# A change to a kernel

A Trainium2 kernel in raw Bass. Each change is traced through the code before it is run; then its result is given, and at the end why.

## The inputs

From the reference program:

~~~python
kernel_name = 'mk_hybrid_d1_jaxref_r4_30c344'
~~~

The reference program's inputs, by name, type and shape:

~~~text
L0_attn_a_x: float32 [16, 1024, 256]
L0_attn_a_log_Lam_real: float32 [64]
L0_attn_a_Lam_imag: float32 [64]
L0_attn_a_B_real: float32 [64, 256]
L0_attn_a_B_imag: float32 [64, 256]
L0_attn_a_C_real: float32 [256, 64]
L0_attn_a_C_imag: float32 [256, 64]
L0_attn_a_D: float32 [256]
L0_attn_a_log_dt: float32 [1]
L0_attn_a_W_out: float32 [256, 256]
L0_attn_a_b_out: float32 [256]
L0_attn_b_Wqkv: float32 [256, 768]
L0_attn_b_bqkv: float32 [768]
L0_attn_b_Wproj: float32 [256, 256]
L0_attn_b_bproj: float32 [256]
L0_ffn_cn_w1: float32 [256, 256]
L0_ffn_cn_b1: float32 [256]
L0_ffn_cn_w2: float32 [256, 128]
L0_ffn_cn_b2: float32 [128]
L0_ffn_cn_w3: float32 [128, 64]
L0_ffn_cn_b3: float32 [64]
L0_ffn_cn_w4: float32 [64, 1]
L0_ffn_cn_b4: float32 [1]
L0_ffn_gc_w1: float32 [256, 128]
L0_ffn_gc_b1: float32 [128]
L0_ffn_gc_w2: float32 [128, 64]
L0_ffn_gc_b2: float32 [64]
L0_ffn_gc_w3: float32 [64, 1]
L0_ffn_gc_b3: float32 [1]
L0_ffn_adaptive_range: float32 [1]
~~~

## The kernel

This version passes the check below. Parts that the changes do not touch are left out, as marked.

~~~python
from contextlib import ExitStack
import numpy as np
import concourse.bass as bass
from concourse import mybir
F32 = mybir.dt.float32
BF16 = mybir.dt.bfloat16
F32R = mybir.dt.float32r
I32 = mybir.dt.int32
ALU = mybir.AluOpType
ACT = mybir.ActivationFunctionType
AX = mybir.AxisListType
P = 128
D = 256
KT = D // P
L = 1024
CH = 512
TT = CH // P
NCH = L // CH
# ... lines 19 to 21 left out
class Chain:
    def __init__(self, eng, sem):
        self.eng, self.sem, self.n = eng, sem, 0
    def __call__(self, instruction):
        self.n += 1
        instruction.then_inc(self.sem, 1)
        self.eng.wait_ge(self.sem, self.n)
def make_identities(nc, sem, identf, identb):
    identity_zero, identity_one = sem("identity_zero"), sem("identity_one")
# ... lines 31 to 40 left out
def ssm_phase(nc, sem, identf, x, x1, log_lam, lam_imag, b_real, b_imag, c_real, c_imag, d_skip, log_dt,
              w_out, b_out, next_loads):
    N = log_lam.shape[0]
    n_chunks = x.shape[0] * NCH
# ... lines 45 to 48 left out
    with ExitStack() as ctx:
        def sb(name, shape, dt=F32):
            return ctx.enter_context(nc.sbuf_tensor("ssm_" + name, shape, dt))
        cos_t, sin_t = sb("cos", [P, L]), sb("sin", [P, L])
# ... lines 53 to 55 left out
        out_cos_w = sb("out_cos_w", [P, D])
        out_sin_w = sb("out_sin_w", [P, D])
# ... lines 58 to 64 left out
        xnT, xnT_lo = [[sb(f"{n}{k}", [P, KT, CH], F32R) for k in range(2)] for n in ("xnT", "xnT_lo")]
        y = [sb(f"y{k}", [P, TT, D]) for k in range(2)]
        stats = [sb(f"stats{k}", [P, TT, 6]) for k in range(2)]
        moments = [sb(f"moments{k}", [P, TT, 2]) for k in range(2)]
        rstd = [sb(f"rstd{k}", [P, TT]) for k in range(2)]
        var_eps = [sb(f"var_eps{k}", [P, TT]) for k in range(2)]
        carrier = sb("carrier", [1, 1])
        minus_half, eps = sb("minus_half", [P, TT]), sb("eps", [P, TT])
        u_cos, u_sin, u = sb("u_cos", [P, CH]), sb("u_sin", [P, CH]), sb("u", [P, CH])
# ... lines 74 to 86 stand in the diff
            pool.wait_ge(eps_added, n + 1)
            if old:
                pool.wait_ge(xn_ready, n - 1)
            nc.gpsimd.tensor_tensor(rstd[k][:, :], var_eps[k][:, :], minus_half[:, :], ALU.pow).then_inc(rstd_ready, 1)
        def normalise(dve, n, it, k, old):
            dve.wait_ge(x_loaded[k], 16 * it + 16)
# ... lines 93 to 102 left out
        def scale(dve, n, k, old):
# ... lines 104 to 106 left out
            for t in range(TT):
                last = nc.vector.tensor_scalar(xn[k][:, t, :], xt[k][:, t, :], moments[k][:, t, 0:1],
                                               rstd[k][:, t:t + 1], ALU.subtract, ALU.mult)
            last.then_inc(xn_ready, 1)
        def low(dve, n, k):
            for f in range(KT):
                dve.wait_ge(xnT_ready, KT * n + f + 1)
                nc.vector.tensor_tensor(xnT_lo[k][:, f, :], turned_ps[:, f, :], xnT[k][:, f, :],
                                        ALU.subtract).then_inc(xnT_lo_ready, 1)
        def evacuate(act, n, k, old):
            act.wait_ge(turned, KT * n + 1)
            if old:
                act.wait_ge(out_ready, n - 1)
            for f in range(KT):
                if f:
                    act.wait_ge(turned, KT * n + f + 1)
                nc.scalar.activation(xnT[k][:, f, :], turned_ps[:, f, :], ACT.Copy).then_inc(xnT_ready, 1)
# ... lines 124 to 132 left out
        with ExitStack() as pre:
            def sbp(name, shape, dt=F32):
                return pre.enter_context(nc.sbuf_tensor("ssm_pre_" + name, shape, dt))
# ... lines 136 to 150 left out
            names = ("columns_loaded", "loaded", "pool_step", "column_step", "dt_ready", "decay_ready", "bst_scaled", "w_turned",
                     "weights_step", "w_evacuated", "out_w_ready", "angle_ready", "cos_angle_ready",
                     "table_done", "steps_ready")
            (columns_loaded, loaded, pool_step, column_step, dt_ready, decay_ready, bst_scaled, w_turned, weights_step,
             w_evacuated, out_w_ready, angle_ready, cos_angle_ready, table_done, steps_ready) = [
                 sem("ssm_pre_" + n) for n in names]
# ... lines 157 to 172 left out
            with nc.Block() as block:
# ... lines 174 to 183 left out
                def _(pool):
                    step = Chain(pool, pool_step)
                    nc.gpsimd.memset(eps[:, :], EPS).then_inc(const_ready, 1)
                    nc.gpsimd.memset(minus_half[:, :], -0.5).then_inc(const_ready, 1)
# ... lines 188 to 195 left out
                    step(nc.gpsimd.tensor_scalar(col[:, 6:7], col[:, 5:6], -1.0, 0.0, ALU.mult, ALU.add))
                    nc.gpsimd.tensor_tensor(decay[:, :], euler[:, :], col[:, 6:7], ALU.pow).then_inc(decay_ready, 1)
                    pool.wait_ge(decay_ready, 1)
                    pool.wait_ge(const_ready, 2)
                    rstds(pool, 0, 0, False)
                @block.vector
                def _(dve):
# ... lines 203 to 212 left out
                    for i in range(3):
                        step(v.tensor_copy(bits[:, i:i + 1], rest))
                        step(v.tensor_copy(col[:, 8 + i:9 + i], bits[:, i:i + 1]))
                        step(v.tensor_tensor(col[:, 12 + i:13 + i], rest, col[:, 8 + i:9 + i], ALU.subtract))
# ... lines 217 to 220 left out
                    for i, (part, c) in enumerate(products):
                        step(v.tensor_scalar(col[:, 18:19], col[:, 8 + part:9 + part], c, None, ALU.mult))
                        step(v.tensor_scalar(col[:, 19:20], col[:, 18:19], ROUND, ROUND, ALU.add, ALU.subtract))
                        step(v.tensor_tensor(col[:, 20:21], col[:, 18:19], col[:, 19:20], ALU.subtract))
                        step(v.tensor_tensor(col[:, 21 + i:22 + i], col[:, total:total + 1], col[:, 20:21], ALU.add))
                        total = 21 + i
                    whole = col[:, total:total + 1]
                    step(v.tensor_scalar(col[:, 28:29], whole, ROUND, ROUND, ALU.add, ALU.subtract))
                    step(v.tensor_tensor(col[:, 29:30], whole, col[:, 28:29], ALU.subtract))
                    step(v.tensor_scalar(col[:, 30:31], col[:, 29:30], ROUND / 4096, ROUND / 4096, ALU.add, ALU.subtract))
                    step(v.tensor_tensor(col[:, 31:32], col[:, 29:30], col[:, 30:31], ALU.subtract))
# ... lines 232 to 238 left out
                    def fraction(dst, src):
                        step(v.tensor_scalar(tmp[:, :], src, ROUND, ROUND, ALU.add, ALU.subtract))
                        step(v.tensor_tensor(dst, src, tmp[:, :], ALU.subtract))
# ... lines 242 to 244 left out
                    step(v.scalar_tensor_tensor(out=ang[:, :], in0=steps[:, :], scalar=col[:, 31:32], in1=ang[:, :],
                                                op0=ALU.mult, op1=ALU.add))
                    step(v.tensor_scalar(tmp[:, :], ang[:, :], ROUND, ROUND, ALU.add, ALU.subtract))
                    v.tensor_tensor(ang[:, :], ang[:, :], tmp[:, :], ALU.subtract).then_inc(angle_ready, 1)
                    dve.wait_ge(w_turned, 1)
# ... lines 250 to 260 left out
                    step(v.tensor_scalar(steps[:, :], ang[:, :], 0.25, None, ALU.add))
                    step(v.tensor_scalar(tmp[:, :], steps[:, :], ROUND, ROUND, ALU.add, ALU.subtract))
                    v.tensor_tensor(steps[:, :], steps[:, :], tmp[:, :], ALU.subtract).then_inc(cos_angle_ready, 1)
                    low(dve, 0, 0)
                    dve.wait_ge(out_w_ready, 1)
                    weights = ((bu_parts, bu_w), (bu_turned_parts, bu_turned_w), (skip_parts, skip_w))
                    for parts, w in weights:
                        last = v.tensor_copy(parts[0][:, :, :], w[:, :, :])
                    step(last)
                    for parts, w in weights:
# ... lines 271 to 276 stand in the diff
                    act.wait_ge(angle_ready, 1)
                    nc.scalar.activation(sin_t[:, :], ang[:, :], ACT.Sin, scale=TWO_PI).then_inc(table_done, 1)
                    act.wait_ge(cos_angle_ready, 1)
                    nc.scalar.activation(cos_t[:, :], steps[:, :], ACT.Sin, scale=TWO_PI).then_inc(table_done, 1)
                    act.wait_ge(table_done, 2)
                @block.tensor
                def _(pe):
# ... lines 284 to 291 left out
                    last.then_inc(w_turned, 1)
# ... lines 293 to 295 left out
                    for m, lhs in enumerate((cl_cos, cl_sin)):
# ... lines 297 to 299 left out
        bu_ps = [ctx.enter_context(nc.psum_tensor(f"ssm_bu{k}", [P, 2, CH], F32)) for k in range(2)]
        out_ps = ctx.enter_context(nc.psum_tensor("ssm_out", [P, TT, D], F32))
        n_steps = n_chunks // 2
        with nc.Block() as block:
            @block.sync
            def _(sp):
                def load(n, k, old):
                    if old:
                        sp.wait_ge(xn_ready, n - 1)
                        sp.wait_ge(xb_ready, n - 1)
                    sp.dma_start(xt[k][:, :, :], xs[n]).then_inc(x_loaded[k], 16)
                def store(n, k):
                    sp.wait_ge(y_ready, n + 1)
# ... lines 313 to 320 left out
                for k in range(2):
                    sp.wait_ge(y_stored[k], 16 * 2)
                for dst, chunk, loaded in next_loads(x1s):
                    sp.dma_start(dst, chunk).then_inc(loaded, 16)
                for n in range(2 * (n_steps - 1) - 1, n_chunks):
                    store(n, n % 2)
                for k in range(2):
# ... lines 328 to 335 stand in the diff
                    if old:
                        pool.wait_ge(y_ready, n - 1)
                    nc.gpsimd.tensor_tensor(xb[k][:, :, :], xt[k][:, :, :],
                                            bias_row[:, :].unsqueeze(1).to_broadcast([P, TT, D]),
                                            ALU.add).then_inc(xb_ready, 1)
                residual_bias(0, 0, 0, False)
                chunk(1, 0, 1, False)
# ... lines 343 to 357 stand in the diff
                                                 ALU.mult, ALU.add).then_inc(w_ready, 1)
# ... lines 359 to 366 stand in the diff
                    if old:
                        dve.wait_ge(y_stored[k], 16 * it)
                    nc.vector.tensor_tensor(y[k][:, :, :], out_ps[:, :, :], xb[k][:, :, :],
# ... lines 370 to 383 stand in the diff
                with dve.Fori(1, n_steps - 1) as it:
                    for k in range(2):
                        slot(2 * it + k, it, k, True, True)
                it = n_steps - 1
                slot(2 * it, it, 0, True, False)
# ... lines 389 to 398 stand in the diff
                    for f in range(KT):
                        pe.wait_ge(xnT_ready, KT * n + f + 1)
                        if old and f == 0:
                            pe.wait_ge(u_parts, n - 1)
                        for m, parts in enumerate((bu_parts, bu_turned_parts)):
                            for i in range(2):
                                pe.matmul(bu_ps[k][:, m, :], parts[i][:, f, :], xnT[k][:, f, :],
                                          start=(f == 0 and i == 0), stop=False)
                    for f in range(KT):
                        pe.wait_ge(xnT_lo_ready, KT * n + f + 1)
                        for m, parts in enumerate((bu_parts, bu_turned_parts)):
                            last = pe.matmul(bu_ps[k][:, m, :], parts[0][:, f, :], xnT_lo[k][:, f, :],
                                             start=False, stop=(f == KT - 1))
                    last.then_inc(bu_ready, 1)
# ... lines 413 to 424 stand in the diff
                project(0, 0, False)
                def slot(n, k, first, old):
                    turn(pe, n + 1, 1 - k, False)
                    project(n + 1, 1 - k, old or k == 1)
                    out(n, k, first)
                slot(0, 0, True, False)
# ... lines 431 to 436 left out
def ffn_semaphores(sem):
    names = ("stats_done moments_done eps_added rstd_ready std_ready z0_ready "
# ... lines 439 to 441 left out
             "prod_ready a_two_ready prods_ready b_pos_ready a_std_ready base_ready y_ready").split()
    return ([sem(f"ffn_x_loaded{c}") for c in range(2 * NCH)], [sem(f"ffn_y_stored{c}") for c in range(2 * NCH)],
            [sem("ffn_" + n) for n in names])
def ffn_phase(nc, sem, shared, start, name, identf, x1, x2, cn, gc, adaptive_range, early=None):
    HALF, QUARTER = D // 2, D // 4
    CHAINS = 2 * NCH
# ... lines 448 to 455 left out
    with ExitStack() as ctx:
        def sb(n, shape, dt=F32):
            return ctx.enter_context(nc.sbuf_tensor(name + n, shape, dt))
        def psum(n, shape):
            return ctx.enter_context(nc.psum_tensor(name + n, shape, F32))
        def sems(names):
            return [sem(name + n) for n in names.split()]
# ... lines 463 to 482 left out
        zT_hi, zT_lo = sb("zT_hi", [P, KT, CH], F32R), sb("zT_lo", [P, KT, CH], F32R)
        zT_hi_other, zT_lo_other = sb("zT_hi_other", [P, KT, CH], F32R), sb("zT_lo_other", [P, KT, CH], F32R)
        h1 = [sb(f"h1_{k}", [P, KT, CH]) for k in range(2)]
        h2 = [sb(f"h2_{k}", [P, CH]) for k in range(2)]
        h3 = sb("h3", [P, CH])
# ... lines 488 to 503 left out
        zT_ps = psum("zTp", [P, CH])
        uv_ps = [psum(f"uvp{k}", [P, 2 * D]) for k in range(2)]
        turned_ps = psum("turned", [P, KT, CH])
# ... lines 507 to 509 left out
        (stats_done, moments_done, eps_added, rstd_ready, std_ready, z0_ready,
# ... lines 511 to 513 left out
         prod_ready, a_two_ready, prods_ready, b_pos_ready, a_std_ready, base_ready, y_ready) = counted
        w1_loaded, loaded, const_ready, weights_rounded, weights_ready, columns_ready = sems(
            "w1_loaded loaded const_ready weights_rounded weights_ready columns_ready")
# ... lines 517 to 542 left out
        with nc.Block() as block:
            @block.sync
            def _(sp):
# ... lines 546 to 548 left out
                def store(it, c):
                    sp.wait_ge(y_ready, CHAINS * it + c + 1)
                    sp.dma_start(ys[CHAINS * (it - start) + c], y[c][:, :, :]).then_inc(y_stored[c], 16)
                with nc.allow_non_contiguous_dma(reason="a few short columns, once"):
# ... lines 553 to 558 left out
                    sp.wait_ge(const_ready, 6)
# ... lines 560 to 563 left out
                def step(it, s, first, second_last, last):
                    more = not second_last
                    if not first:
                        store(it - 1, 0)
                        store(it - 1, 1)
                    if more:
                        load(it + 2, 0)
                        load(it + 2, 1)
                    if not first:
                        store(it - 1, 2)
                        store(it - 1, 3)
                    if more:
                        load(it + 2, 2)
                        load(it + 2, 3)
# ... lines 578 to 583 left out
            def _(pool):
                g = nc.gpsimd
                g.memset(eps[:, :], EPS).then_inc(const_ready, 1)
                g.memset(minus_half[:, :], -0.5).then_inc(const_ready, 1)
                g.memset(ones2[:, :, :], 1.0).then_inc(const_ready, 1)
                g.memset(minus_ones2[:, :, :], -1.0).then_inc(const_ready, 1)
                g.memset(w4[:, :], 0.0).then_inc(const_ready, 1)
                g.memset(base_ones[:, :], 1.0).then_inc(const_ready, 1)
                pool.wait_ge(const_ready, 6)
                def rstds(it, s, c):
                    n = CHAINS * it + c
                    pool.wait_ge(moments_done, n + 1)
                    g.tensor_tensor(var_eps[:, :], of_batch(moments, it, c)[:, :, 1], eps[:, :], ALU.add).then_inc(eps_added, 1)
# ... lines 597 to 601 left out
                def after_two(it, j):
                    pool.wait_ge(coupling_ready, PAIRS * it + 2 + j + 1)
                    one, two = c_pos[0][j], c_pos[1][j]
                    g.tensor_tensor(b_two[j][:, :, :], one[:, :, :], two[:, :, :], ALU.add)
                    g.tensor_tensor(prod[:, :, :], one[:, :, :], two[:, :, :], ALU.mult).then_inc(prod_ready, 1)
                    pool.wait_ge(prod_ready, 2 * it + j + 1)
                    g.tensor_tensor(a_two[j][:, :, :], ones2[:, :, :], prod[:, :, :], ALU.subtract).then_inc(a_two_ready, 1)
                    pool.wait_ge(a_two_ready, 2 * it + j + 1)
                def base(it, s, j):
# ... lines 611 to 616 left out
                    g.tensor_tensor(a_three[:, :, :], a_two[j][:, :, :], prod_a[:, :, :], ALU.subtract)
                    g.tensor_tensor(b_pos[j][:, :, :], b_two[j][:, :, :], prod_b[:, :, :], ALU.add).then_inc(b_pos_ready, 1)
                    pool.wait_ge(b_pos_ready, n + 1)
                    for k in range(2):
                        g.tensor_tensor(a_std[j][:, :, k], a_three[:, :, k], of_batch(std, it, 2 * j + k)[:, :], ALU.add)
                    g.tensor_tensor(b_neg[j][:, :, :], b_pos[j][:, :, :], minus_ones2[:, :, :], ALU.mult).then_inc(a_std_ready, 1)
                    pool.wait_ge(a_std_ready, n + 1)
                    for k in range(2):
# ... lines 625 to 628 left out
                        for t in range(TT):
                            last = g.tensor_scalar(y[c][:, t, :], of_batch(z0, it, c)[:, t, :], a_std[j][:, t, k:k + 1],
                                                   of_batch(moments, it, c)[:, t, 0:1], ALU.mult, ALU.add)
                        last.then_inc(base_ready, 1)
                def step(it, s, first, second_last, last):
                    if first:
                        rstds(it + 1, 1 - s, 0)
                    if not last:
                        rstds(it + 1, 1 - s, 1)
                    if not first:
                        base(it - 1, 1 - s, 1)
                    if not last:
                        rstds(it + 1, 1 - s, 2)
                        rstds(it + 1, 1 - s, 3)
                    after_two(it, 0)
                    after_two(it, 1)
                    if not second_last:
                        rstds(it + 2, s, 0)
                    base(it, s, 0)
# ... lines 648 to 652 left out
            def _(dve):
# ... lines 654 to 672 left out
                def normalise(it, s, c):
                    before = it - len(z0[c])
                    if before >= start:
                        dve.wait_ge(y_ready, CHAINS * before + c + 1)
                    dve.wait_ge(rstd_ready, CHAINS * it + c + 1)
                    for t in range(TT):
                        last = v.tensor_scalar(of_batch(z0, it, c)[:, t, :], xt[c][:, t, :], of_batch(moments, it, c)[:, t, 0:1],
                                               rstd[c][:, t:t + 1], ALU.subtract, ALU.mult)
                    last.then_inc(z0_ready, 1)
                def low(it, c, f):
                    dve.wait_ge(zT_hi_ready, KT * (CHAINS * it + c) + f + 1)
                    v.tensor_tensor(zT_lo[:, f, :], zT_ps[:, :], zT_hi[:, f, :], ALU.subtract).then_inc(zT_lo_ready, 1)
                def low_at_start(c, f):
# ... lines 686 to 689 left out
                    v.tensor_tensor(lo[:, f, :], banks_at_start[c % 2][f], hi[:, f, :], ALU.subtract).then_inc(zT_lo_ready, 1)
                def couple(it, p):
                    g, i, j = PAIRS * it + p, p // 2, p % 2
                    if i == 0:
                        dve.wait_ge(global_ready, 3 * (it + 1))
                        v.tensor_scalar(kappa[:, j, 0:1], tanh_global[:, j:j + 1], ar_cols[:, 2:3], 0.1, ALU.mult,
                                        ALU.add).then_inc(kappa_pos, 1)
# ... lines 697 to 701 left out
                    if i == 0:
                        v.tensor_scalar(c_neg[j][:, :, :], tanh_token[:, :, :], ar_cols[:, 1:2], kappa[:, j, 1:2],
                                        ALU.mult, ALU.add)
                    v.tensor_scalar(c_pos[i][j][:, :, :], tanh_token[:, :, :], ar_cols[:, 0:1], kappa[:, j, 0:1],
                                    ALU.mult, ALU.add).then_inc(coupling_ready, 1)
                    dve.wait_ge(coupling_ready, g + 1)
                def rotate(s, m):
                    i, c, k, j = m // CHAINS, m % CHAINS, m % 2, m // 2 % 2
                    old, new = (uv0(s, c), uv1[c]) if i == 0 else (uv1[c], uv1[c])
                    for t in range(TT):
                        last = v.scalar_tensor_tensor(out=new[:, t, 0:D], in0=old[:, t, D:2 * D],
                                                      scalar=c_pos[i][j][:, t, k:k + 1], in1=old[:, t, 0:D],
                                                      op0=ALU.mult, op1=ALU.add)
                    last.then_inc(rotated, 1)
                def rotate_other(s, c):
                    k, j = c % 2, c // 2
                    old = uv0(s, c)
                    for t in range(TT):
                        last = v.scalar_tensor_tensor(out=uv1[c][:, t, D:2 * D], in0=old[:, t, 0:D],
                                                      scalar=c_neg[j][:, t, k:k + 1], in1=old[:, t, D:2 * D],
                                                      op0=ALU.mult, op1=ALU.add)
                    last.then_inc(rotated, 1)
                def finish(it, s, c):
# ... lines 725 to 734 left out
                    last.then_inc(y_ready, 1)
# ... lines 736 to 746 left out
                def step(it, s, first, second_last, last):
                    for m in range(SLOTS):
                        c = prepared_in(m)
                        if c is not None and not last and m != 2:
                            low(it + 1, c, m % 2)
                        if m == 0 and first:
                            measure(it + 1, 1 - s, 0)
                            normalise(it + 1, 1 - s, 0)
                        if m == 0 and not last:
                            measure(it + 1, 1 - s, 1)
                        if m == 0 and not first:
                            finish(it - 1, 1 - s, 0)
                        if m == 0 and not last:
                            low(it + 1, 0, 0)
                        if m == 0 and not first:
                            finish(it - 1, 1 - s, 1)
                        if m == 1 and not first:
                            behind(it - 1, 1 - s, PAIRS - 1)
                        if m == 1 and not last:
                            normalise(it + 1, 1 - s, 1)
                        if m in (4, 6) and not last:
                            measure(it + 1, 1 - s, m // 2)
                        if m in (4, 6) and not first:
                            finish(it - 1, 1 - s, m // 2)
                        if m in (5, 7) and not last:
                            normalise(it + 1, 1 - s, m // 2)
                        if m % 2 and m >= 3:
                            behind(it, s, (m - 3) // 2)
                        if m == 10 and not second_last:
                            measure(it + 2, s, 0)
                        if m == 11 and not second_last:
                            normalise(it + 2, s, 0)
# ... lines 779 to 812 left out
            def _(act):
                a = nc.scalar.activation
                def high(it, c, f, old):
# ... lines 816 to 818 left out
                    a(zT_hi[:, f, :], zT_ps[:, :], ACT.Copy, accum_out=sums[:, c, f:f + 1]).then_inc(zT_hi_ready, 1)
                def keep(it, s, c, t):
# ... lines 821 to 824 left out
                    a(uv0(s, c)[:, t, :], uv_ps[t % 2][:, :], ACT.Copy).then_inc(uv_free, 1)
# ... lines 826 to 860 left out
                def step(it, s, first, second_last, last):
                    for m in range(SLOTS):
                        old = not first or m >= 2
                        c = prepared_in(m) if not last else None
                        pair = (m - 3) // 2 if m % 2 and m >= 3 else None
                        if m % 2:
                            if pair is not None:
                                gelu3(it, pair, not first or pair > 0)
                            elif not first:
                                gelu3(it - 1, PAIRS - 1, True)
                            if m == 1:
                                context(it, 2)
                            if c is not None:
                                high(it + 1, c, 1, True)
                            gelu1(it, m, old)
                            gelu2(it, m - 1, not first or m >= 3)
                            if pair is not None:
                                tanh(it, pair, not first or pair > 0)
                            elif not first:
                                tanh(it - 1, PAIRS - 1, True)
                            if c is not None:
                                for t in range(TT):
                                    keep(it + 1, 1 - s, c, t)
                        else:
                            if c is not None:
                                high(it + 1, c, 0, True)
                            if m:
                                gelu2(it, m - 1, not first or m >= 3)
                            elif not first:
                                gelu2(it - 1, SLOTS - 1, True)
                            if m == 0:
                                context(it, 0)
                            gelu1(it, m, old)
                            if m == 0:
                                context(it, 1)
# ... lines 896 to 915 left out
            def _(pe):
# ... lines 917 to 928 left out
                def products(it, c, tiles, first, parts):
                    pe.wait_ge(zT_lo_ready, KT * (CHAINS * it + c + 1))
                    for t in tiles:
                        n, cols = TT * (CHAINS * it + c) + t, slice(t * P, (t + 1) * P)
                        if not first or t >= 2:
                            pe.wait_ge(uv_free, n - 1)
                        terms = [(parts[0], wuv_hi), (parts[0], wuv_lo), (parts[1], wuv_hi)]
# ... lines 936 to 994 left out
                def step(it, s, first, second_last, last):
                    for m in range(SLOTS):
                        c = prepared_in(m) if not last else None
                        pair = (m - 3) // 2 if m % 2 and m >= 3 else None
                        if m % 2:
                            if pair is not None:
                                layer3(it, pair, first and pair == 0)
                            elif not first:
                                layer3(it - 1, PAIRS - 1, False)
                            if m == 1:
                                context(it, 2, first)
                            if c is not None:
                                turn_z(it + 1, 1 - s, c, 1, False)
                            turn(it, s, m, False)
                            layer2(it, m - 1, first and m == 1)
                            if m == 1:
                                pe.wait_ge(global_ready, 3 * (it + 1))
                            if pair is not None:
                                layer4(it, pair, first and pair == 0)
                            elif not first:
                                layer4(it - 1, PAIRS - 1, False)
                            if c is not None:
                                both_products(it + 1, c)
                        else:
                            if c is not None:
                                turn_z(it + 1, 1 - s, c, 0, False)
                            if m:
                                layer2(it, m - 1, False)
                            elif not first:
                                layer2(it - 1, SLOTS - 1, False)
                            if m == 0:
                                context(it, 0, first)
                            turn(it, s, m, first and m == 0)
                            if m == 0:
                                context(it, 1, first)
# ... lines 1030 to 1051 left out
def attention_phase(nc, sem, identf, identb, x2, x3, wqkv, bqkv, wproj, bproj, qk_scratch, v_scratch):
# ... lines 1053 to 1104 left out
        before = X_PROLOGUE + sum(x_count(i) for i in range(b)) if isinstance(b, int) else \
# ... lines 1106 to 1115 left out
    with ExitStack() as ctx:
        def sb(n, shape, dt=F32):
            return ctx.enter_context(nc.sbuf_tensor("att_" + n, shape, dt))
        def psum(n, shape):
            return ctx.enter_context(nc.psum_tensor("att_" + n, shape, F32))
# ... lines 1121 to 1153 left out
        x_loaded = [sem(f"att_x_loaded{s}") for s in range(2)]
        v_loaded = [sem(f"att_v_loaded{s}") for s in range(2)]
        res_loaded = [sem(f"att_res_loaded{k}") for k in range(2)]
        out_stored = [sem(f"att_out_stored{k}") for k in range(2)]
        tail_loaded = [sem(f"att_tail_loaded{r}") for r in range(4)]
        max_moved = [sem(f"att_max_moved{k}") for k in range(2)]
        side_staged = [sem(f"att_staged{k}") for k in range(2)]
        laid_out = [sem(f"att_laid_out{k}") for k in range(2)]
        side_stored = [sem(f"att_stored{k}") for k in range(2)]
        (low_free, v_free, wq_loaded, loaded, const_ready, zero_max, weights_ready, mask_zero, mask_ready, above_ready, rounded, split_done, stats_done, moments_done, eps_added, rstd_ready,
         xn_ready, x_full, x_free, hi_ready, parts_ready, v_ready, v_stored, s1_full, s1_free, row_max_ready,
         row_max_turned, s2_full, exp_done, pv_done, o_free, recip_ready, bias_added, tail_full, y_done, yT_done, out_added) = [sem("att_" + n) for n in (
# ... lines 1166 to 1200 left out
        with nc.Block() as block:
            @block.sync
            def _(sp):
# ... lines 1204 to 1297 left out
                sp.wait_ge(const_ready, 2)
# ... lines 1299 to 1307 left out
                sp.wait_ge(const_ready, 4)
# ... lines 1309 to 1329 left out
            def _(pool):
# ... lines 1331 to 1333 left out
                g.memset(staged[0][:, :, :], 0.0).then_inc(const_ready, 1)
                g.memset(staged[1][:, :, :], -1.0).then_inc(const_ready, 1)
                def rstds(hb):
                    pool.wait_ge(moments_done, hb + 1)
                    g.tensor_tensor(var_eps[:, :], moments[:, :, 1], eps[:, :], ALU.add).then_inc(eps_added, 1)
# ... lines 1339 to 1347 left out
                def split(hb, j, index):
                    n = 6 * (hb - 3) + j
                    k = n % len(full)
                    pool.wait_ge(x_free, index + 1 - X_PROLOGUE)
                    if j < KT:
                        high, low = xnT[0][:, j, :], xnT[1][:, j, :]
                    else:
                        high, low = parts[:, j - KT, 0, :], parts[:, j - KT, 1, :]
                        pool.wait_ge(side_stored[(j - KT) // 2], 32 * hb)
                    g.tensor_copy(high, full[k][:, :]).then_inc(rounded, 1)
                    pool.wait_ge(rounded, n + 1)
                    g.tensor_tensor(low, full[k][:, :], high.bitcast(F32), ALU.subtract).then_inc(split_done, 1)
# ... lines 1360 to 1375 left out
                def make_above():
# ... lines 1377 to 1386 left out
                    for s in range(2):
                        g.memset(vs[s][:, :, HD:HD + 1], 1.0).then_inc(const_ready, 1)
                    pool.wait_ge(const_ready, 4)
# ... lines 1390 to 1410 left out
                def v_bias(hb, e, index):
# ... lines 1412 to 1415 left out
                    g.tensor_tensor(v_tok[:, 2 * e:2 * e + 2, :], v_tok[:, 2 * e:2 * e + 2, :],
                                    bv_row[:, :].unsqueeze(1).to_broadcast([P, 2, D]), ALU.add).then_inc(v_ready, 1)
                def bias(b, r):
                    pool.wait_ge(res_loaded[r % 2], 32 * b + 16 * (r // 2 + 1))
                    g.tensor_tensor(x_res[r % 2][:, :, :], x_res[r % 2][:, :, :],
                                    bp_row[:, :].unsqueeze(1).to_broadcast([P, 2, D]), ALU.add).then_inc(bias_added, 1)
# ... lines 1422 to 1464 left out
                for r in range(4):
                    pool.wait_ge(tail_loaded[r], 16)
                    g.tensor_tensor(tail_res[r], tail_res[r], bp_row[:, :].unsqueeze(1).to_broadcast([P, 2, D]),
                                    ALU.add).then_inc(bias_added, 1)
            @block.vector
            def _(dve):
# ... lines 1471 to 1501 left out
                def low(hb, j, index):
                    dve.wait_ge(hi_ready, 6 * hb + j + 1)
                    bank, freed = x_bank(index), low_free
                    if j < KT:
                        v.tensor_tensor(xnT[1][:, j, :], bank[:, :], xnT[0][:, j, :], ALU.subtract).then_inc(freed, 1)
                    else:
                        j -= KT
                        v.scalar_tensor_tensor(out=parts[:, j, 1, :], in0=bank[:, :], scalar=b_qk[:, j:j + 1],
                                               in1=parts[:, j, 0, :], op0=ALU.add, op1=ALU.subtract).then_inc(parts_ready, 1)
# ... lines 1511 to 1549 left out
                def add(b, r, index):
                    dve.wait_ge(x_full, index + 1)
                    dve.wait_ge(bias_added, 4 * b + r + 1)
                    v.tensor_tensor(x_res[r % 2][:, :, :], x_ps[:, :].rearrange("p (t d) -> p t d", t=2),
                                    x_res[r % 2][:, :, :], ALU.add).then_inc(x_free, 1)
# ... lines 1555 to 1592 left out
                v.tensor_tensor(wq[1][:, :, D:3 * D], wq_raw[:, :, D:3 * D], wq[0][:, :, D:3 * D],
                                ALU.subtract).then_inc(weights_ready, 1)
# ... lines 1595 to 1623 left out
                for r in range(4):
                    dve.wait_ge(tail_full, 7 + r)
                    dve.wait_ge(bias_added, 4 * (NB - 1) + r + 1)
                    v.tensor_tensor(tail_res[r], tail_out[r][:, :].rearrange("p (t d) -> p t d", t=2), tail_res[r],
                                    ALU.add).then_inc(out_added, 1)
            @block.scalar
            def _(act):
# ... lines 1631 to 1640 left out
                def project(hb, j, index):
                    bank = x_bank(index)
                    act.wait_ge(x_full, index + 1)
                    if j < 6 and index >= X_PROLOGUE:
# ... lines 1645 to 1647 left out
                        if j < KT:
                            a(full[n % len(full)][:, :], bank[:, :], ACT.Copy).then_inc(x_free, 1)
# ... lines 1650 to 1652 left out
                    elif j < KT:
                        a(xnT[0][:, j, :], bank[:, :], ACT.Copy).then_inc(hi_ready, 1)
# ... lines 1655 to 1659 left out
                    else:
# ... lines 1661 to 1663 left out
                        a(v_tok[:, 2 * e:2 * e + 2, :], bank[:, :].rearrange("p (t d) -> p t d", t=2),
                          ACT.Copy).then_inc(v_free if index < X_PROLOGUE else x_free, 1)
                def turned(r, index):
                    act.wait_ge(x_full, index + 1)
                    a(yT[r % 2][:, :, :], x_ps[:, :].rearrange("p (k n) -> p k n", k=KT), ACT.Copy).then_inc(x_free, 1)
                def evacuate(quad, e, heads_index):
# ... lines 1670 to 1672 left out
                    a(o_sb[:, e, :], o_ps[:, :], ACT.Copy).then_inc(o_free, 1)
# ... lines 1674 to 1701 left out
                for r in range(4):
                    act.wait_ge(tail_full, 3 + r)
                    a(tail_yT[r], tail_turned[r][:, :].rearrange("p (k n) -> p k n", k=KT), ACT.Copy).then_inc(yT_done, 1)
            @block.tensor
            def _(pe):
# ... lines 1707 to 1717 left out
                def diagonals(unit, end):
                    cols, col = [], 0
# ... lines 1720 to 1787 left out
                def project(hb, s, j, index):
# ... lines 1789 to 1805 left out
                    elif j < 6:
                        cols = slice((j - 2) * P, (j - 1) * P)
# ... lines 1808 to 1915 left out
def mixed_layer(nc, ins, out):
# ... lines 1917 to 1921 left out
    with ExitStack() as ctx:
        def sem(name):
            return ctx.enter_context(nc.semaphore(name))
        identf = ctx.enter_context(nc.sbuf_tensor("identf", [P, P], F32))
        identb = ctx.enter_context(nc.sbuf_tensor("identb", [P, P], BF16))
        make_identities(nc, sem, identf, identb)
        ffn_shared = ffn_semaphores(sem)
        with ExitStack() as first:
            early = [first.enter_context(nc.sbuf_tensor(f"ffn1_x{c}", [P, TT, D], F32)) for c in range(2 * NCH)]
            ssm_phase(nc, sem, identf, x, x1, *ssm,
                      lambda chunks: [(early[c][:, :, :], chunks[c], ffn_shared[0][c]) for c in range(2 * NCH)])
            ffn_phase(nc, sem, ffn_shared, 0, "ffn1_", identf, x1, x2, coupling, global_context, adaptive_range, early)
        attention_phase(nc, sem, identf, identb, x2, x3, *attention, qk_scratch, v_scratch)
        ffn_phase(nc, sem, ffn_shared, x.shape[0] // 2, "ffn2_", identf, x3, out, coupling, global_context, adaptive_range)
# ... lines 1936 to 1957 left out
~~~

## The check

Each version is built for the chip and then run in the instruction-level simulator with its race detector on. The run must end, and the outputs must be finite and agree with the reference within bounds. A version can fail by a data race, a semaphore race, a deadlock, NaN or inf, wrong values, a read of memory that it has not written, or a refusal by the build. The simulator fills memory that was never written with NaN and refuses most reads of bytes that still belong to an earlier tile.

## Change 1, to the kernel above

~~~diff
--- before.py
+++ after.py
@@ -74,13 +74,15 @@
         w = [sb(f"w{k}", [P, CH]) for k in range(2)]
         w_cos = [sb(f"w_cos{k}", [P, CH]) for k in range(2)]
         w_sin = [sb(f"w_sin{k}", [P, CH]) for k in range(2)]
+        w_hi, w_lo = [[sb(f"{n}{k}", [P, 2, CH], F32R) for k in range(2)] for n in ("w_hi", "w_lo")]
+        out_parts = [sb(f"out_p{i}", [P, 2, D], F32R) for i in range(2)]
         turned_ps = ctx.enter_context(nc.psum_tensor("ssm_turned", [P, KT, CH], F32))
         x_loaded = [sem(f"ssm_x_loaded{k}") for k in range(2)]
         y_stored = [sem(f"ssm_y_stored{k}") for k in range(2)]
         (stats_done, moments_done, eps_added, rstd_ready, xn_ready, turned, xnT_ready, xnT_lo_ready, bu_ready, u_parts, u_ready,
-         w_ready, w_turned, out_ready, xb_ready, y_ready, const_ready) = [sem("ssm_" + n) for n in (
+         w_ready, w_back, w_hi_ready, w_lo_ready, out_ready, xb_ready, y_ready, const_ready) = [sem("ssm_" + n) for n in (
              "stats_done", "moments_done", "eps_added", "rstd_ready", "xn_ready", "turned", "xnT_ready", "xnT_lo_ready", "bu_ready",
-             "u_parts", "u_ready", "w_ready", "w_turned", "out_ready", "xb_ready", "y_ready", "const_ready")]
+             "u_parts", "u_ready", "w_ready", "w_back", "w_hi_ready", "w_lo_ready", "out_ready", "xb_ready", "y_ready", "const_ready")]
         def rstds(pool, n, k, old):
             pool.wait_ge(moments_done, n + 1)
             nc.gpsimd.tensor_tensor(var_eps[k][:, :], moments[k][:, :, 1], eps[:, :], ALU.add).then_inc(eps_added, 1)
@@ -271,6 +273,13 @@
                         v.tensor_tensor(parts[1][:, :, :], w[:, :, :], parts[0][:, :, :], ALU.subtract)
                     v.tensor_copy(out_cos_w[:, :], m_ps[:, 0, 0:D])
                     step(v.tensor_copy(out_sin_w[:, :], m_ps[:, 1, 0:D]))
+                    turns = (out_cos_w, out_sin_w)
+                    for m, turn_w in enumerate(turns):
+                        last = v.tensor_copy(out_parts[0][:, m, :], turn_w[:, :])
+                    step(last)
+                    for m, turn_w in enumerate(turns):
+                        last = v.tensor_tensor(out_parts[1][:, m, :], turn_w[:, :], out_parts[0][:, m, :], ALU.subtract)
+                    step(last)
                 @block.scalar
                 def _(act):
                     evacuate(act, 0, 0, False)
@@ -328,8 +337,18 @@
                     sp.wait_ge(y_stored[k], 16 * n_steps)
             @block.gpsimd
             def _(pool):
+                def add_parts(n):
+                    pool.wait_ge(u_parts, n + 1)
+                    nc.gpsimd.tensor_tensor(u[:, :], u_cos[:, :], u_sin[:, :], ALU.add).then_inc(u_ready, 1)
+                def split(n, k):
+                    for m, turned_w in enumerate((w_cos[k], w_sin[k])):
+                        pool.wait_ge(w_hi_ready, 2 * n + m + 1)
+                        nc.gpsimd.tensor_tensor(w_lo[k][:, m, :], turned_w[:, :], w_hi[k][:, m, :].bitcast(F32),
+                                                ALU.subtract).then_inc(w_lo_ready, 1)
                 def chunk(n, it, k, old):
                     rstds(pool, n, k, old)
+                    add_parts(n - 1)
+                    split(n - 1, 1 - k)
                     residual_bias(n, it, k, old)
                 def residual_bias(n, it, k, old):
                     pool.wait_ge(x_loaded[k], 16 * it + 16)
@@ -343,15 +362,18 @@
                 with pool.Fori(1, n_steps) as it:
                     for k in range(2):
                         chunk(2 * it + k, it, k, True)
+                add_parts(n_chunks - 1)
+                split(n_chunks - 1, 1)
             @block.vector
             def _(dve):
+                def turn_back(n, k):
+                    cos_k, sin_k = cos_t[:, k * CH:(k + 1) * CH], sin_t[:, k * CH:(k + 1) * CH]
+                    dve.wait_ge(bu_ready, n + 1)
+                    dve.wait_ge(u_ready, n)
+                    nc.vector.tensor_tensor(u_cos[:, :], bu_ps[k][:, 0, :], cos_k, ALU.mult)
+                    nc.vector.tensor_tensor(u_sin[:, :], bu_ps[k][:, 1, :], sin_k, ALU.mult).then_inc(u_parts, 1)
                 def scan(n, k, old):
                     cos_k, sin_k = cos_t[:, k * CH:(k + 1) * CH], sin_t[:, k * CH:(k + 1) * CH]
-                    dve.wait_ge(bu_ready, n + 1)
-                    nc.vector.tensor_tensor(u_cos[:, :], bu_ps[k][:, 0, :], cos_k, ALU.mult)
-                    nc.vector.tensor_tensor(u_sin[:, :], bu_ps[k][:, 1, :], sin_k, ALU.mult).then_inc(u_parts, 1)
-                    dve.wait_ge(u_parts, n + 1)
-                    nc.vector.tensor_tensor(u[:, :], u_cos[:, :], u_sin[:, :], ALU.add).then_inc(u_ready, 1)
                     dve.wait_ge(u_ready, n + 1)
                     nc.vector.tensor_tensor_scan(w[k][:, :], decay[:, 0:1].to_broadcast([P, CH]), u[:, :],
                                                  w[1 - k][:, CH - 1:CH] if k else 0.0,
@@ -359,8 +381,8 @@
                     dve.wait_ge(w_ready, n + 1)
                     if old:
                         dve.wait_ge(out_ready, n - 1)
-                    nc.vector.tensor_tensor(w_cos[k][:, :], w[k][:, :], cos_k, ALU.mult)
-                    nc.vector.tensor_tensor(w_sin[k][:, :], w[k][:, :], sin_k, ALU.mult).then_inc(w_turned, 1)
+                    nc.vector.tensor_tensor(w_cos[k][:, :], w[k][:, :], cos_k, ALU.mult).then_inc(w_back, 1)
+                    nc.vector.tensor_tensor(w_sin[k][:, :], w[k][:, :], sin_k, ALU.mult).then_inc(w_back, 1)
                 def residual(n, it, k, old):
                     dve.wait_ge(out_ready, n + 1)
                     dve.wait_ge(xb_ready, n + 1)
@@ -370,14 +392,19 @@
                                             ALU.add).then_inc(y_ready, 1)
                 normalise(dve, 1, 0, 1, False)
                 scale(dve, 1, 1, False)
+                dve.wait_ge(bu_ready, 1)
+                cos_0, sin_0 = cos_t[:, 0:CH], sin_t[:, 0:CH]
+                nc.vector.tensor_tensor(u_cos[:, :], bu_ps[0][:, 0, :], cos_0, ALU.mult)
+                nc.vector.tensor_tensor(u_sin[:, :], bu_ps[0][:, 1, :], sin_0, ALU.mult).then_inc(u_parts, 1)
                 scan(0, 0, False)
                 def slot(n, it, k, old, more):
                     low(dve, n + 1, 1 - k)
                     if more:
                         normalise(dve, n + 2, it + 1, k, True)
-                    scan(n + 1, 1 - k, old or k == 1)
+                    turn_back(n + 1, 1 - k)
                     if more:
                         scale(dve, n + 2, k, True)
+                    scan(n + 1, 1 - k, old or k == 1)
                     residual(n, it, k, old)
                 slot(0, 0, 0, False, True)
                 slot(1, 0, 1, False, True)
@@ -389,10 +416,17 @@
                 residual(2 * it + 1, it, 1, True)
             @block.scalar
             def _(act):
+                def round_turned(n, k):
+                    for m, turned_w in enumerate((w_cos[k], w_sin[k])):
+                        act.wait_ge(w_back, 2 * n + m + 1)
+                        nc.scalar.activation(w_hi[k][:, m, :], turned_w[:, :], ACT.Copy).then_inc(w_hi_ready, 1)
                 evacuate(act, 1, 1, False)
+                round_turned(0, 0)
                 with act.Fori(1, n_steps) as it:
                     for k in range(2):
                         evacuate(act, 2 * it + k, k, True)
+                        round_turned(2 * it + k - 1, 1 - k)
+                round_turned(n_chunks - 1, 1)
             @block.tensor
             def _(pe):
                 def project(n, k, old):
@@ -413,12 +447,13 @@
                 def out(n, k, first):
                     if not first:
                         pe.wait_ge(y_ready, n)
-                    pe.wait_ge(w_turned, n + 1)
+                    pe.wait_ge(w_lo_ready, 2 * n + 2)
                     for t in range(TT):
                         cols = slice(t * P, (t + 1) * P)
                         terms = [(xnT[k][:, f, cols], skip_parts[i][:, f, :]) for f in range(KT) for i in range(2)]
                         terms += [(xnT_lo[k][:, f, cols], skip_parts[0][:, f, :]) for f in range(KT)]
-                        terms += [(w_cos[k][:, cols], out_cos_w[:, :]), (w_sin[k][:, cols], out_sin_w[:, :])]
+                        terms += [(w_hi[k][:, m, cols], out_parts[i][:, m, :]) for m in range(2) for i in range(2)]
+                        terms += [(w_lo[k][:, m, cols], out_parts[0][:, m, :]) for m in range(2)]
                         for i, (lhs, rhs) in enumerate(terms):
                             last = pe.matmul(out_ps[:, t, :], lhs, rhs, start=(i == 0), stop=(i == len(terms) - 1))
                     last.then_inc(out_ready, 1)
~~~

### Trace

1. The diff, hunk by hunk.
 - Allocation: `w_hi`, `w_lo` (two each of [128, 2, 512] F32R) and `out_parts` (two of [128, 2, 256] F32R) are added. Semaphore `w_turned` gives way to `w_back`, `w_hi_ready` and `w_lo_ready`.
 - Preamble, vector: `out_parts[0]` and `out_parts[1]` are made from `out_cos_w`, `out_sin_w`.
 - Pool: `add_parts` (u_cos + u_sin into `u`) and `split` (into `w_lo`) join `chunk`, with a tail after the loop.
 - Vector: `scan` loses its products and the add. `turn_back` does the products, and `scale` now stands before `scan`.
 - Scalar: `round_turned` writes `w_hi`.
 - Tensor: `out` waits on `w_lo_ready` and uses six split terms in place of two.

2. Space and banks. `w_hi` and `w_lo` take 4 x 4096 bytes and `out_parts` 2 x 2048, so 20 KiB per partition is added. The whole total cannot be formed because allocations are left out. The visible large ones (cos and sin 8 KiB, xnT pairs 16, y 8, u tiles 6, w tiles 12, early 16) leave much room below the roughly 208 KiB that the Trainium skill gives under SBUF. PSUM does not change: bu 4 banks, out 2, turned 2.

3. Names. Does a new semaphore name collide? The preamble unpacks its own `w_turned` in the same function scope, so the old main loop in fact used that semaphore, already at 1. The new names `w_back`, `w_hi_ready`, `w_lo_ready` are absent from the printed preamble list, so they start at 0 and their counts begin clean.

4. `out_parts`. `step(v.tensor_copy(out_sin_w...))` waits, with the `out_cos_w` copy earlier on the same FIFO queue. The two copies into `out_parts[0]` are followed by `step(last)`; the subtractions then read them, and another `step(last)` closes. Slices m = 0 and 1 cover the whole tensor. The tensor engine first reads `out_parts` in the second `nc.Block()`, after the vector program of the first has waited. Written before use.

5. Operand legality. `split` runs on GpSimd with `w_cos`, `w_hi` and `w_lo`, all SBUF; `add_parts` likewise. No PSUM operand reaches GpSimd. `w_hi` is an F32R output of an ACT Copy, as `xnT` is. The subtraction with `.bitcast(F32)` into an F32R output has the same form as attention's `split`. The new matmuls pair F32R with F32R: lhs [128, 128], rhs [128, 256], 256 fp32 columns, half a bank. `start=(i == 0)` for t = 1 clears bits in the bank that holds t = 0, but t = 0's group is complete by then, and only bits are cleared, as the PSUM page of the Trainium skill states.

6. `u_cos`, `u_sin` and `u`. Chunk 0: vector writes the products and `u_parts` reaches 1; `add_parts(0)` waits for 1 and sets `u_ready` to 1; `scan(0)` waits for 1. Chunk 1: `turn_back(1)` has `dve.wait_ge(u_ready, n)`, that is 1, so the pool has finished reading `u_cos`. Can `add_parts(1)` overwrite `u` while `scan(0)` reads it? It waits `u_parts` 2, raised by `turn_back(1)`, which follows the wait `w_ready` 1 inside `scan(0)`. Closed, and the same for n = 7: `u_parts` 8 comes after `w_ready` 7. The `u_cos` write carries no increment, but `u_sin` follows it on the strict FIFO vector queue and carries one.

7. `bu_ps`. `project(n)` waits `u_parts, n - 1`, so `turn_back(n-2)` has read that buffer; n = 2 needs 1. The products still increment `u_parts` once per chunk, so the bank count holds.

8. `w_cos`, `w_hi`, `w_lo` reuse. `scan(0)` raises `w_back` to 1, 2. `round_turned(0)` waits 1 then 2 and raises `w_hi_ready` to 1, 2; `split(0)` raises `w_lo_ready` to 1, 2; `out(0)` waits 2. For n = 2, `scan(2, 0, True)` waits `out_ready` 1: `out(0)` followed `w_lo_ready` 2, which followed `w_hi_ready` 2, so pool and scalar have both left `w_cos[0]`. `round_turned(2)` waits `w_back` 5, raised after that `out_ready` wait, so `w_hi[0]` is no longer read by `out(0)`. `w_lo[0]` inherits the order through `w_hi_ready` 5. The first scan on a reused slot has its `out_ready` wait, since slot 1 passes `old or k == 1`, which is true.

9. Deadlock, first trips. Pool runs `residual_bias(0)`, `rstds(1)` and `add_parts(0)` (needs the vector products after `scale(1)`), then `split(0)`. Scalar runs `evacuate(1)` then `round_turned(0)`; `evacuate(1)` needs the turn of chunk 1, which the tensor engine does before `out(0)`. `scan(0)` needs only `u_ready` 1. Vector then does `low(1)`, normalise 2, `turn_back(1)` (`bu_ready` 2) and `scale(2)`. That scale needs `rstds(2)`, behind `split(0)` and `residual_bias(1)`; neither needs anything later from vector. `scan(1)` follows with `u_ready` 2 from `add_parts(1)`, issued before `split(1)`.

10. Middle trip. `split(1)` needs `round_turned(1)`, behind `evacuate(2)`, which waits turned 5 and `out_ready` 1. Turn 2 needs `scale(2)`, and that precedes `scan(1)`. `residual_bias(2)` waits `y_ready` 1 from `residual(0)`, which needs `out(0)`. Would `scale(3)` in slot 1 need `residual(1)`, which stands after it? `rstds(3)` sits behind `residual_bias(2)` only, needing `y_ready` 1. In slot 2, `scale(4)` sits behind `residual_bias(3)`, needing `y_ready` 2 from `residual(1)`, already issued. No cycle.

11. Last trip, N = n_chunks. Pool's loop ends with `chunk(N-1)`: `add_parts(N-2)`, `split(N-2)`, and `residual_bias(N-1)` waiting `y_ready` N-2. Vector has done `residual(N-3)` by then. The tail's `add_parts(N-1)` meets `turn_back(N-1)`, and `split(N-1, 1)` meets `round_turned(N-1, 1)`; the parity is 1 because N is even. `w_lo_ready` ends at 2N, the value that `out(N-1)` waits for.

12. Values. The terms hi·hi, hi·lo and lo·hi for both m reproduce the product up to lo·lo. Index m pairs `w_cos` with `out_cos_w` and `w_sin` with `out_sin_w` throughout.

13. Weighing. No fault has been found. The riskiest new access is the pool's overwrite of `u` and the vector's rewrite of `u_cos`; `dve.wait_ge(u_ready, n)` and the `w_ready` wait close them. What remains open is only unprinted allocations. The forecast is that the version passes.

Verdict before the run: it passes the check (chance of passing: 90 in 100).

### Result

The version passed the check. It also gave the right result on a Trainium2 chip.

## Why change 1 passed

A near version read memory that it had not written, or went out of bounds:

~~~text
RuntimeError: Attempt to read data for sbuf tensor ssm_w_cos0 (id: 55) accessed memory that's uninitialized
~~~

From that version to this one:

~~~diff
--- before.py
+++ after.py
@@ -81,7 +81,7 @@
         y_stored = [sem(f"ssm_y_stored{k}") for k in range(2)]
         (stats_done, moments_done, eps_added, rstd_ready, xn_ready, turned, xnT_ready, xnT_lo_ready, bu_ready, u_parts, u_ready,
-         w_ready, w_turned, w_hi_ready, w_lo_ready, out_ready, xb_ready, y_ready, const_ready) = [sem("ssm_" + n) for n in (
+         w_ready, w_back, w_hi_ready, w_lo_ready, out_ready, xb_ready, y_ready, const_ready) = [sem("ssm_" + n) for n in (
              "stats_done", "moments_done", "eps_added", "rstd_ready", "xn_ready", "turned", "xnT_ready", "xnT_lo_ready", "bu_ready",
-             "u_parts", "u_ready", "w_ready", "w_turned", "w_hi_ready", "w_lo_ready", "out_ready", "xb_ready", "y_ready", "const_ready")]
+             "u_parts", "u_ready", "w_ready", "w_back", "w_hi_ready", "w_lo_ready", "out_ready", "xb_ready", "y_ready", "const_ready")]
         def rstds(pool, n, k, old):
             pool.wait_ge(moments_done, n + 1)
@@ -382,6 +382,6 @@
                     if old:
                         dve.wait_ge(out_ready, n - 1)
-                    nc.vector.tensor_tensor(w_cos[k][:, :], w[k][:, :], cos_k, ALU.mult).then_inc(w_turned, 1)
-                    nc.vector.tensor_tensor(w_sin[k][:, :], w[k][:, :], sin_k, ALU.mult).then_inc(w_turned, 1)
+                    nc.vector.tensor_tensor(w_cos[k][:, :], w[k][:, :], cos_k, ALU.mult).then_inc(w_back, 1)
+                    nc.vector.tensor_tensor(w_sin[k][:, :], w[k][:, :], sin_k, ALU.mult).then_inc(w_back, 1)
                 def residual(n, it, k, old):
                     dve.wait_ge(out_ready, n + 1)
@@ -419,5 +419,5 @@
                 def round_turned(n, k):
                     for m, turned_w in enumerate((w_cos[k], w_sin[k])):
-                        act.wait_ge(w_turned, 2 * n + m + 1)
+                        act.wait_ge(w_back, 2 * n + m + 1)
                         nc.scalar.activation(w_hi[k][:, m, :], turned_w[:, :], ACT.Copy).then_inc(w_hi_ready, 1)
                 evacuate(act, 1, 1, False)
~~~

The version holds because the new counter has a name that nothing rebinds. The preamble in `ssm_phase` unpacks `names` into variables that include `w_turned`, in the same function scope. Its `last.then_inc(w_turned, 1)` leaves that semaphore at 1. A nested function called later sees the rebound name.

In the near version, `act.wait_ge(w_turned, 2 * n + m + 1)` asks for 1 when n = 0 and m = 0. The preamble's increment meets it, so scalar can read `w_cos[0]` before the vector write. The message names exactly that tensor, `ssm_w_cos0`. Every later wait would also be one increment early (not run). Renaming to `w_back` makes the first wait depend on the `w_cos` product.

The kernel before the change also used the rebound `w_turned`. There `out(0)` came after `project(1)`, whose `xnT_lo_ready` wait needs `low(1)`, queued on vector after `scan(0)`. Later `out(n)` waited `y_ready, n`, raised by a residual queued after `scan(n)`. The new scalar reader has no such second wait.

The rule comes from the code's name scope. The message confirms which read it harms.

The trace in hindsight. The forecast was right. Step 3 decided it: it saw that the preamble rebinds `w_turned`, already at 1, and that `w_back` is not in the preamble list. Step 8 then counted `w_back` from 0 correctly.

Step 10 is false in "`rstds(3)` sits behind `residual_bias(2)` only": the pool queue also puts `add_parts(1)` and `split(1)` before it. `split(1)` waits for `w_hi_ready` 4, from `round_turned(1)` behind `evacuate(2)`. That needs `turned` 5 and `out_ready` 1, neither dependent on slot 1's later vector work, so no cycle follows.

Step 13 ranks the `u` and `u_cos` reuse as riskiest, while the near version broke at the semaphore name. Step 2 rested on left-out allocations; the result settles that the space suffices.

To carry over. When a change gives a semaphore new waits in a nested function, check whether a later unpacking in the enclosing scope rebinds that name, and what value the rebound semaphore already holds. An old wait that was early may have been covered by other waits that a new reader on another engine lacks.
